# A change to a kernel

A Trainium2 kernel in raw Bass for eight cores. Each change is traced through the code before it is run; then its result is given, and at the end why.

## The inputs

From the reference program:

~~~python
kernel_name = 'mk_recurrent_d1_jaxref_2048_cb9241'
def setup_inputs(seed: int = 0):
    np.random.seed(seed)
    _w = jnp.asarray
    def _L0_attn_setup():
        import jax, jax.numpy as jnp
        import numpy as np
        B, L, DM, H, N = (4, 4096, 2048, 32, 128)
        HD = DM // H
        key = jax.random.key(seed)
        ks = jax.random.split(key, 6)
        x = jax.random.normal(ks[0], (B, L, DM), dtype=jnp.float32)
        Wx = jax.random.normal(ks[1], (DM, 2 * N + H), dtype=jnp.float32) * 0.02
        Wg = jax.random.normal(ks[2], (DM, DM), dtype=jnp.float32) * 0.02
        bg = jnp.zeros((DM,), dtype=jnp.float32)
        Wo = jax.random.normal(ks[3], (DM, DM), dtype=jnp.float32) * 0.02
        A = -1.0 + 0.1 * jax.random.normal(ks[4], (H, N), dtype=jnp.float32)
        Dp = jnp.ones((H,), dtype=jnp.float32)
        return {'x': x, 'Wx': Wx, 'Wg': Wg, 'bg': bg, 'Wo': Wo, 'A': A, 'Dp': Dp}
    _L0_attn_in = _L0_attn_setup()
    def _L0_ffn_setup():
        import jax, jax.numpy as jnp
        import numpy as np
        DIM = 2048
        INNER = 8192
        EPS_RMS = 1e-06
        EPS_Q = 1e-05
        def simple_rms_norm(x, dim):
            rms = jnp.sqrt(jnp.mean(x * x, axis=-1, keepdims=True) + EPS_RMS)
            return x / rms * dim ** (-0.5)
        def activation_quant(x):
            scale = 127.0 / jnp.clip(jnp.max(jnp.abs(x), axis=-1, keepdims=True), EPS_Q)
            return jnp.clip(jnp.round(x * scale), -128, 127) / scale
        def weight_quant(w):
            return jnp.sign(w) * jnp.mean(jnp.abs(w))
        def bit_linear(x, w, b, dim_in):
            x_norm = simple_rms_norm(x, dim_in)
            x_q = activation_quant(x_norm)
            w_q = weight_quant(w)
            return jnp.einsum('bsd,od->bso', x_q, w_q) + b
        key = jax.random.key(seed)
        k1, k2, k3, k4, k5 = jax.random.split(key, 5)
        bound1 = 1.0 / np.sqrt(DIM)
        bound2 = 1.0 / np.sqrt(INNER)
        return {'x': jax.random.normal(k1, (4, 2048, DIM), dtype=jnp.float32), 'w1': jax.random.uniform(k2, (INNER, DIM), jnp.float32, -bound1, bound1), 'b1': jax.random.uniform(k3, (INNER,), jnp.float32, -bound1, bound1), 'w2': jax.random.uniform(k4, (DIM, INNER), jnp.float32, -bound2, bound2), 'b2': jax.random.uniform(k5, (DIM,), jnp.float32, -bound2, bound2)}
    _L0_ffn_in = _L0_ffn_setup()
    _d = {
        "L0_attn_x": _L0_attn_in["x"],
        "L0_attn_Wx": _L0_attn_in["Wx"],
        "L0_attn_Wg": _L0_attn_in["Wg"],
        "L0_attn_bg": _L0_attn_in["bg"],
        "L0_attn_Wo": _L0_attn_in["Wo"],
        "L0_attn_A": _L0_attn_in["A"],
        "L0_attn_Dp": _L0_attn_in["Dp"],
        "L0_ffn_w1": _L0_ffn_in["w1"],
        "L0_ffn_b1": _L0_ffn_in["b1"],
        "L0_ffn_w2": _L0_ffn_in["w2"],
        "L0_ffn_b2": _L0_ffn_in["b2"],
    }
    _x0 = _d["L0_attn_x"]
    _d["L0_attn_x"] = jax.random.normal(jax.random.fold_in(jax.random.key(seed), 1), (4, 2048, 2048), dtype=_x0.dtype)
    del _x0
    return _d
~~~

## The kernel

This version passes the check below. Parts that the changes do not touch are left out, as marked.

~~~python
import numpy as np
import ml_dtypes
from contextlib import ExitStack
import concourse.bass as bass
import concourse.mybir as mybir
from concourse.bass_utils import run_bass_kernel_spmd
F32 = mybir.dt.float32
BF16 = mybir.dt.bfloat16
I32 = mybir.dt.int32
AF = mybir.ActivationFunctionType
ALU = mybir.AluOpType
AX = mybir.AxisListType
B_, T, D = 4, 2048, 2048
H, N, HD = 32, 128, 64
INNER = 8192
TOWN = 1024
NCORES = 8
SQD = float(np.sqrt(D))
MAGIC = 12582912.0
def build_program():
    nc = bass.Bass("TRN2", target_bir_lowering=False)
    def dram(name, shape, dt, kind="ExternalInput"):
        return nc.dram_tensor(name, shape, dt, kind=kind).ap()
# ... lines 24 to 33 left out
    w2_hbm = dram("w2blk", [64, 128, 2048], F32)
# ... lines 35 to 41 left out
    S2_hbm = dram("S2sc", [24, 128, 512], F32, "Internal")
    s_hbm = dram("ssc", [32, 128, 512], F32, "Internal")
    al2_hbm = dram("al2sc", [1, 128], F32, "Internal")
    EARLY = [[(0, 0)], [(0, 1)], [(1, 0), (1, 1), (0, 2)], [(1, 2), (0, 3), (1, 3)],
             [(2, 0), (2, 1), (0, 4), (1, 4)], [(2, 2), (2, 3), (0, 5), (1, 5)],
             [(2, 4), (2, 5), (0, 6), (1, 6)], [(2, 6), (0, 7), (1, 7), (2, 7)]]
    NE = sum(len(tile) for tile in EARLY)
    GROUPS = [g for tile in EARLY for g in tile] + [(ib, t) for ib in range(3, 16) for t in range(8)]
    BLOCK_END = [max(n for n, g in enumerate(GROUPS) if g[0] == ib) + 1 for ib in range(16)]
    def early_groups(L):
        first = sum(len(g) for g in EARLY[:L])
        return range(first, first + len(EARLY[L]))
    def sign_of(n):
        return 4 * (n // 8 + 1) + (n % 8) // 2 if n % 2 == 0 and n // 8 < 15 else None
    def resum_of(n):
        return (n - 65) // 4 if n >= 65 and n % 4 == 1 else None
    def own_turn(n):
        return n - 32 if 32 <= n < 40 else None
    def other_factors_of(n):
        if n in (32, 36):
            return 8 + (n - 32) // 4
        return 10 + (n - 44) // 2 if 44 <= n < 56 and n % 2 == 0 else None
    def other_turn(n):
        return 8 + (n - 41) // 2 if 41 <= n < 56 and n % 2 else None
    def turn_of(n):
        return own_turn(n) if own_turn(n) is not None else other_turn(n)
    def proj_step(n):
        return n - 56 if 56 <= n < 60 else None
    U0 = 61
    def unit_of(n):
        return n - U0 if U0 <= n < U0 + 64 else None
    def weigh_of(n):
        return (n - U0 - 4) // 2 if n >= U0 + 4 and (n - U0) % 2 == 0 else None
    def ysum_of(n):
        return (n - U0 - 6) // 2 if n >= U0 + 6 and (n - U0) % 2 == 0 else None
# ... lines 77 to 85 left out
    PLACE1 = {q: i for i, (q, sg, _) in enumerate(ORDER1) if sg}
    REPLACE1 = {q: i for i, (q, sg, _) in enumerate(ORDER1) if not sg}
    ORDER2 = []
    for q in range(64):
        ORDER2.append((q, True, q < 48))
        if 16 <= q < 48 and q % 2:
            ORDER2.append((48 + (q - 16) // 2, False, True))
    SIGNS2 = [sum(s for _, s, _ in ORDER2[:i + 1]) for i in range(len(ORDER2))]
    SUMS2 = [sum(a for _, _, a in ORDER2[:i + 1]) for i in range(len(ORDER2))]
    PLACE2 = {q: i for i, (q, sign, _) in enumerate(ORDER2) if sign}
    LAST_SUM = max(i for i in range(len(ORDER2)) if ORDER2[i][2])
    def sums_upto(q):
        return [i for i in range(PLACE2[q] + 1) if ORDER2[i][2]]
    def f2_tile_end(db, t):
        return 8 * (16 * db + 15) + t + 1 if db < 3 else 8 * 60 + 4 * (t + 1)
    with ExitStack() as ctx:
        base = nc.sbuf_base
        base = (base + 31) // 32 * 32
        def sb(name, at, cols, dt):
            return nc.alloc_sbuf_tensor_at(name, [128, cols], dt, offset=base + at)
        KB = 1024
# ... lines 107 to 114 left out
        a1col = sb("a1col", 1664, 24, F32)
        alphas = sb("alphas", 1760, 96, F32)
        aw1 = sb("aw1", 2176, 128, F32)
# ... lines 118 to 157 left out
        w2f = [sb(f"w2f{i}", (6 + 8 * i) * KB, 2048, F32) for i in range(3)]
        sg2 = [sb(f"sg2_{i}", at * KB, 2048, BF16) for i, at in enumerate((30, 34, 102, 106))]
        b2B = [sb(f"b2B{i}", (118 + 2 * i) * KB, 512, F32) for i in range(2)]
        al2B = sb("al2B", 3584, 128, F32)
        zb8 = [sb(f"zb8_{i}", (126 + 2 * i) * KB, 512, F32) for i in range(8)]
        zb = [sb(f"zb{i}", at * KB, 512, F32) for i, at in enumerate((110, 112, 114, 116, 122, 124))]
        sin = [sb(f"sin{i}", (126 + 2 * i) * KB, 512, F32) for i in range(4)]
        xin = [sb(f"xin{i}", (134 + 2 * i) * KB, 512, F32) for i in range(4)]
        sin8 = [sb(f"sin8_{i}", (6 + 2 * i) * KB, 512, F32) for i in range(8)]
        xin8 = [sb(f"xin8_{i}", (22 + 2 * i) * KB, 512, F32) for i in range(4)]
        pm = ctx.enter_context(nc.psum_tensor("pm", [128, 4096], F32))
        pmb = pm.bitcast(BF16)
        def S(name):
            return ctx.enter_context(nc.semaphore(name))
# ... lines 172 to 203 left out
        sgn2, abs2, f2_done = S("sgn2"), S("abs2"), S("f2_done")
        ev2_dve, ev2_act = S("ev2_dve"), S("ev2_act")
        S2_out = [S(f"S2_out{i}") for i in range(8)]
        al2_v, al2_out, al2_in = S("al2_dve"), S("al2_out"), S("al2_in")
        b2_in = [S(f"b2_in{i}") for i in range(2)]
        z_in = [S(f"z_in{i}") for i in range(6)]
        s_in = [S(f"s_in{i}") for i in range(4)]
        xf_in = [S(f"xf_in{i}") for i in range(4)]
        s8_in, x8_in = [S(f"s8_in{i}") for i in range(8)], [S(f"x8_in{i}") for i in range(8)]
        fz_done, si_done, ms_done, ax_done = S("fz_done"), S("si_done"), S("ms_done"), S("ax_done")
        o_out = [S(f"o_out{i}") for i in range(6)]
        block = ctx.enter_context(nc.Block())
        def bank(b):
            return pm[:, b * 512:(b + 1) * 512]
        def bank_bf(b):
            return pmb[:, b * 1024:(b + 1) * 1024]
        def w2_ready(i):
            first = PLACE2[48]
            if i < first:
                return w2_in[i % 3], 16 * (i // 3 + 1)
            return w2p_in[i % 3], 16 * ((i - first) // 3 + 1)
        def s_place(v):
            return sin[v % 4] if v < 24 else sin8[v - 24]
        def x_place(v):
            return xin[v % 4] if v < 24 else xin8[v - 24] if v < 28 else xin[v - 28]
        def s_ready(v):
            return (s_in[v % 4], 16 * (v // 4 + 1)) if v < 24 else (s8_in[v - 24], 16)
        def x_ready(v):
            return (xf_in[v % 4], 16 * (v // 4 + 1)) if v < 24 else (x8_in[v - 24], 16)
        def gate_banks(c):
            return pm[:, 3072:4096] if c % 2 else pm[:, 0:1024]
        def spread_banks(c):
            return pm[:, 2048:3072] if c % 2 else pm[:, 1024:2048]
        def sl_of(ib):
            return sl[ib] if ib < 4 else sl[ib % 2]
        def xl_ready(L):
            if L < 3:
                return xh_in[L], 16
            if L < 8:
                return xo_in[L % 3], 16 * (L // 3)
            return x_in[L % 2], 16 * ((L - 8) // 2 + 1)
        def x_tile(L):
            return xo[L % 3] if L < 8 else xt[L % 2]
        def normed_tile(L):
            return xno[L] if L < 8 else xnb[L % 2]
        def w1_ready(i):
            return w1_in[i % 3], 16 * (i // 3 + 1)
        def wo_of(t):
            return range((0, 10, 18, 25, 32)[min(t, 4)], (10, 18, 25, 32, 32)[min(t, 4)])
        def wo_bank(u):
            return bank((0, 1, 2, 3, 6, 7)[u % 6])
        def by_chunks(dst, i, half):
            return dst.rearrange("p (k t) -> p k t", k=16)[:, 8 * half:8 * half + 8, i * 128:(i + 1) * 128]
        def src_bank(b):
            return bank_bf(b).rearrange("p (k t) -> p k t", k=8)
        @block.sync
        def _(e):
# ... lines 261 to 282 left out
                        e.wait_ge(q2_done, 8 * (t - 1) + 2 * c + 2)
                    e.dma_start(out=row[:, c * 2048:(c + 1) * 2048].rearrange("p (b i) -> p b i", b=4),
                                in_=S1_hbm[t, 4 * c:4 * c + 4].rearrange("b p i -> p b i")).then_inc(row_in[c], 16)
            e.wait_ge(z_done, 32)
            def b2_load(db):
                e.dma_start(out=b2B[db % 2][:], in_=b2B_hbm[:, db * 512:(db + 1) * 512]).then_inc(b2_in[db % 2], 16)
            def final_loads(v):
                db, t = v // 8, v % 8
                if v in (8, 16):
                    e.wait_ge(fz_done, v)
                    b2_load(db + 1)
                if v == 0:
                    for i in range(8):
                        e.wait_ge(S2_out[i], 16 * 3)
                if db < 3:
                    if v >= 6:
                        e.wait_ge(o_out[v % 6], 16 * (v // 6))
                    e.dma_start(out=zb[v % 6][:], in_=S2_hbm[v]).then_inc(z_in[v % 6], 16)
                    if v >= 4:
                        e.wait_ge(ms_done, v - 3)
                elif v == 24:
                    e.wait_ge(sgn2, 64)
                e.dma_start(out=s_place(v)[:], in_=s_hbm[v]).then_inc(s_ready(v)[0], 16)
                if 4 <= v < 24:
                    e.wait_ge(ax_done, v - 3)
                if v == 28:
                    e.wait_ge(ax_done, 24)
                e.dma_start(out=x_place(v)[:],
                            in_=x_hbm[TOWN + t * 128:TOWN + (t + 1) * 128, db * 512:(db + 1) * 512]
                            ).then_inc(x_ready(v)[0], 16)
            def store_out(v):
                e.wait_ge(ax_done, v + 1)
                e.dma_start(out=out_hbm[(v % 8) * 128:(v % 8 + 1) * 128, (v // 8) * 512:(v // 8 + 1) * 512],
                            in_=zb[v % 6][:]).then_inc(o_out[v % 6], 16)
            for i in range(PLACE2[48]):
                if i >= 3:
                    e.wait_ge(sgn2, SIGNS2[i - 3])
                    e.wait_ge(abs2, SUMS2[i - 3])
                e.dma_start(out=w2f[i % 3][:], in_=w2_hbm[ORDER2[i][0]]).then_inc(w2_in[i % 3], 16)
                if i == 8:
                    e.wait_ge(q2_done, 64)
                    for j in range(3):
                        e.wait_ge(s_out[j], 16 * (11, 11, 10)[j])
                    b2_load(0)
                    b2_load(1)
            for v in range(32):
                final_loads(v)
                if v >= 3:
                    store_out(v - 3)
            for v in range(29, 32):
                store_out(v)
            for b in range(6):
                e.wait_ge(o_out[b], 16 * (6 if b < 2 else 5))
        @block.scalar
        def _(e):
            for dst, src in ((eyeb, eyeb_hbm), (At, At_hbm), (Dpc, Dpc_hbm), (bgc, bgc_hbm), (onehot, onehot_hbm)):
                e.dma_start(out=dst[:], in_=src).then_inc(const_in, 16)
            e.dma_start(out=maskc[:64], in_=maskc_hbm).then_inc(const_in, 16)
            def sign1(q):
                ib, i = q // 4, PLACE1[q]
                if q % 4 == 0 and ib >= 4:
                    e.wait_ge(f1_done, BLOCK_END[ib - 4 if ib < 6 else ib - 2])
                e.wait_ge(*w1_ready(i))
                e.activation(out=sl_of(ib)[:, (q % 4) * 2048:(q % 4 + 1) * 2048], in_=w1f[i % 3][:],
                             func=AF.Sign).then_inc(sgn1, 1)
            def resum(q):
                i = REPLACE1[q]
                e.wait_ge(*w1_ready(i))
                e.activation(out=w1f[i % 3][:], in_=w1f[i % 3][:], func=AF.Abs,
                             accum_out=aw1[:, q:q + 1]).then_inc(resum1, 1)
            def store1(n):
                ib, t = GROUPS[n]
                e.wait_ge((ev1_dve, ev1_act)[n % 2], n // 2 + 1)
                e.dma_start(out=S1_hbm[t, ib], in_=ev1[n % 4][:]).then_inc(s1_out[n % 4], 16)
            def evict1(n):
                if n % 2:
                    e.wait_ge(f1_done, n + 1)
                    if n >= 4:
                        e.wait_ge(s1_out[n % 4], 16 * (n // 4))
                    e.activation(out=ev1[n % 4][:], in_=bank(n % 4), func=AF.Copy).then_inc(ev1_act, 1)
                    store1(n - 1)
                    store1(n)
            def normed(L):
                o = 24 * (L % 2)
                e.wait_ge(nb_done, L + 1)
                if L >= 10:
                    e.wait_ge(tr_done, 2 * (L - 1))
                elif L >= 8:
                    e.wait_ge(v_done, 8)
                    e.wait_ge(xn_done, 8)
                e.activation(out=normed_tile(L)[:], in_=x_tile(L)[:], func=AF.Identity, scale=ls[:, o + 10:o + 11],
                             bias=ls[:, o + 12:o + 13]).then_inc(xn_done, 1)
            def evict_xn(L):
                if L == 0:
                    e.wait_ge(f1_done, max(BLOCK_END[2:4]))
                if L == 8:
                    e.wait_ge(tr_done, 16)
                e.wait_ge(tr_done, 2 * L + 1)
                e.activation(out=by_chunks(xnT_ow if L < 8 else xnT_ot, L % 8, 0), in_=src_bank(4),
                             func=AF.Copy).then_inc(evx_a, 1)
# ... lines 383 to 412 left out
            def unit(r):
                h, d, a = r // 2, d_t[r % 6], a_t[r % 3]
                e.wait_ge(dm_done, r + 1)
                e.activation(out=d[:], in_=d[:], func=AF.Ln, bias=1.0).then_inc(ln_done, 1)
                e.wait_ge(ln_done, r + 1)
                if r >= 3:
                    e.wait_ge(sc_done, r - 2)
                e.activation(out=a[:], in_=d[:], func=AF.Exp, scale=At[:, h:h + 1]).then_inc(ex_done, 1)
                e.wait_ge(ex_done, r + 1)
                e.activation(out=d[:], in_=d[:], func=AF.Square).then_inc(dd_done, 1)
            for n in range(NE, 128):
                L, p, r = other_factors_of(n), proj_step(n), unit_of(n)
# ... lines 425 to 439 left out
            for c in range(16):
                e.wait_ge(pg_done, c + 1)
                if c >= 1:
                    e.wait_ge(yf_done, c)
                e.activation(out=gt[:], in_=gate_banks(c), func=AF.Sigmoid, bias=bgc[:, c:c + 1]).then_inc(gt_done, 1)
            def wo_evict(u):
                e.wait_ge(wo_done, u + 1)
                if u >= 3:
                    e.wait_ge(s_out[u % 3], 16 * (u // 3))
                e.activation(out=sev[u % 3][:], in_=wo_bank(u), func=AF.Copy).then_inc(sev_done, 1)
                e.wait_ge(sev_done, u + 1)
                e.dma_start(out=s_hbm[u], in_=sev[u % 3][:]).then_inc(s_out[u % 3], 16)
            for t in range(8):
                us = list(wo_of(t))
                for c in range(4):
                    n = 4 * t + c
                    rc = row[:, c * 2048:(c + 1) * 2048]
                    e.wait_ge(z_done, n + 1)
                    e.activation(out=rc, in_=rc, func=AF.Gelu).then_inc(ge_done, 1)
                for c in range(4):
                    n = 4 * t + c
                    e.wait_ge(ge_done, n + 1)
                    if n >= 1:
                        e.wait_ge(sq2_done, n)
                    if c == 0 and t >= 1:
                        e.wait_ge(hst, 6 * t)
                    if c == 0 and t == 4:
                        e.wait_ge(wo_done, 32)
                    e.activation(out=k2T[t][:, 0:2048], in_=row[:, c * 2048:(c + 1) * 2048], func=AF.Square,
                                 accum_out=hs[:, c:c + 1]).then_inc(sq2_done, 1)
                if t == 7:
                    for q in range(2):
                        e.wait_ge(w2_in[q], 16)
                        e.activation(out=sg2[q][:], in_=w2f[q][:], func=AF.Sign).then_inc(sgn2, 1)
                for u in us:
                    wo_evict(u)
# ... lines 476 to 485 left out
                for p in range(8):
                    n = 8 * t + p
                    e.wait_ge(tp_done, n + 1)
                    e.activation(out=k2T[t][:, p * 1024:(p + 1) * 1024], in_=bank_bf(4 + n % 2), func=AF.Copy).then_inc(tev_done, 1)
            def silu(v):
                e.wait_ge(fz_done, v + 1)
                e.activation(out=zb[v % 6][:], in_=zb[v % 6][:], func=AF.Silu).then_inc(si_done, 1)
            for db in range(4):
                for q in range(16 * db + 3, min(64, 16 * db + 19)) if db else range(2, 19):
                    i = PLACE2[q]
                    e.wait_ge(*w2_ready(i))
                    if q < 4:
                        e.wait_ge(q2_done, 64)
                    else:
                        e.wait_ge(f2_done, 8 * (q - 3))
                    e.activation(out=sg2[q % 4][:], in_=w2f[i % 3][:], func=AF.Sign).then_inc(sgn2, 1)
                    if q >= 53:
                        for v in (2 * (q - 53), 2 * (q - 53) + 1):
                            silu(v)
                if db < 3:
                    for t in range(1, 8, 2):
                        v = 8 * db + t
                        e.wait_ge(f2_done, f2_tile_end(db, t))
                        if v >= 8:
                            e.wait_ge(S2_out[v % 8], 16 * (v // 8))
                        else:
                            for i in range(2):
                                e.wait_ge(s_out[i], 16 * 11)
                        e.activation(out=zb8[v % 8][:], in_=bank(t), func=AF.Copy).then_inc(ev2_act, 1)
            for v in range(22, 32):
                silu(v)
        @block.vector
        def _(e):
            ns = 0
            e.memset(onesf[:], 1.0).then_inc(ones_set, 1)
            def abs_sum1(q):
                i = PLACE1[q]
                e.wait_ge(*w1_ready(i))
                e.reduce_sum(out=aw1[:, q:q + 1], in_=w1f[i % 3][:], axis=AX.X, apply_absolute_value=True).then_inc(abs1, 1)
            def evict1(n):
                if n % 2 == 0:
                    e.wait_ge(f1_done, n + 1)
                    if n >= 4:
                        e.wait_ge(s1_out[n % 4], 16 * (n // 4))
                    e.tensor_copy(ev1[n % 4][:], bank(n % 4)).then_inc(ev1_dve, 1)
            def evict_xn(L):
                e.wait_ge(tr_done, 2 * L + 2)
                if L == 0:
                    e.wait_ge(f1_done, max(BLOCK_END[2:4]))
                e.tensor_copy(by_chunks(xnT_ow if L < 8 else xnT_ot, L % 8, 1), src_bank(5)).then_inc(evx_d, 1)
            def moments(L):
                o = 24 * (L % 2)
                e.wait_ge(*xl_ready(L))
                for j in range(4):
                    e.bn_stats(out=bnb[:, 6 * j:6 * j + 6], in_=x_tile(L)[:, j * 512:(j + 1) * 512]).then_inc(bn_done, 1)
                e.wait_ge(bn_done, 5 * L + 4)
                if L >= 2:
                    e.wait_ge(xn_done, L - 1)
                e.bn_aggr(out=ls[:, o + 4:o + 6], in_=bnb[:]).then_inc(bn_done, 1)
                e.wait_ge(bn_done, 5 * L + 5)
            for L in range(8):
                o = 24 * (L % 2)
                def c_(i, w=1):
                    return ls[:, o + i:o + i + w]
                def evict_early(halves):
                    ev = [n for n in early_groups(L - 1) if n % 2 == 0] if L else []
                    for n in ev[:1] if halves == 0 else ev[1:]:
                        evict1(n)
                moments(L)
                e.tensor_scalar(out=c_(7), in0=c_(5), scalar1=1e-5, scalar2=None, op0=ALU.add).then_inc(pin_done, 1)
                e.tensor_scalar(out=c_(8), in0=c_(5), scalar1=1.0 + 1e-6, scalar2=1e-11, op0=ALU.mult,
                                op1=ALU.add).then_inc(pin_done, 1)
                e.reduce_max(out=c_(2), in_=x_tile(L)[:], axis=AX.X).then_inc(mm_done, 1)
                e.wait_ge(pw_done, L + 1)
                e.scalar_tensor_tensor(out=c_(12), in0=c_(4), scalar=-1.0, in1=c_(10), op0=ALU.mult,
# ... lines 561 to 590 left out
            def other_factors(L):
                o = 24 * (L % 2)
                moments(L)
                e.tensor_scalar(out=ls[:, o + 7:o + 8], in0=ls[:, o + 5:o + 6], scalar1=1e-5, scalar2=None,
                                op0=ALU.add).then_inc(pin_done, 1)
            def other_bias(L):
                o = 24 * (L % 2)
                e.wait_ge(pw_done, L + 1)
                e.scalar_tensor_tensor(out=ls[:, o + 12:o + 13], in0=ls[:, o + 4:o + 5], scalar=-1.0,
                                       in1=ls[:, o + 10:o + 11], op0=ALU.mult, op1=ALU.mult).then_inc(nb_done, 1)
            def project(p):
                idx = (2, 3, 0, 1)[p]
                c0 = idx * 512
                e.wait_ge(e_set, p + 1)
                e.tensor_copy(ehl[:64, c0:c0 + 512], etmp[:64]).then_inc(hi_set, 1)
                e.wait_ge(hi_set, p + 1)
                e.tensor_sub(ehl[32:64, c0:c0 + 512], etmp[32:64], ehl[32:64, c0:c0 + 512]).then_inc(lo_set, 1)
                if idx >= 2:
                    e.wait_ge(pC_done, p + 1)
                    e.tensor_copy(Cfm[:, p * 512:(p + 1) * 512], bank(6)).then_inc(C_set, 1)
            def product(r):
                if r == 0:
                    e.wait_ge(eB_set, 4)
                    e.wait_ge(pE_done, 4)
                if r >= 6:
                    if r % 2:
                        e.wait_ge(py_done, (r - 5) // 2)
                    else:
                        e.wait_ge(sc_done, r - 4)
                half = r % 2
                e.wait_ge(pu_done, r + 1)
                e.tensor_mul(d_t[r % 6][:], eB[:, half * TOWN:(half + 1) * TOWN], pm[:, 2048:3072]).then_inc(dm_done, 1)
            def scan(r):
                d = d_t[r % 6]
                e.wait_ge(ex_done, r + 1)
                e.wait_ge(dd_done, r + 1)
                if r % 2:
                    e.wait_ge(sc_done, r)
                e.tensor_tensor_scan(out=d[:], data0=a_t[r % 3][:], data1=d[:],
                                     initial=d_t[(r - 1) % 6][:, TOWN - 1:TOWN] if r % 2 else 0.0,
                                     op0=ALU.mult, op1=ALU.add).then_inc(sc_done, 1)
            def weigh(h):
                e.wait_ge(sc_done, 2 * h + 2)
                if h == 0:
                    e.wait_ge(C_set, 2)
                d = d_t[(2 * h + 1) % 6]
                e.tensor_mul(d[:], d[:], Cfm[:]).then_inc(yp_done, 1)
# ... lines 638 to 658 left out
            e.wait_ge(resum1, 16)
            e.reduce_sum(out=alphas[:, 82:83], in_=aw1[:, 0:64], axis=AX.X).then_inc(al_v, 1)
            e.wait_ge(py_done, 32)
            e.tensor_copy(yhl[:64], pm[:64, 3072:4096]).then_inc(yhi_set, 1)
# ... lines 663 to 670 left out
                e.wait_ge(sf_done, c + 1)
                e.wait_ge(gt_done, c + 1)
                e.tensor_mul(yfB[:, c * TOWN:(c + 1) * TOWN], sf[:], gt[:]).then_inc(yf_done, 1)
            e.wait_ge(al_p, 1)
            e.tensor_scalar(out=a1col[:, 0:8], in0=qsm[:, 64:72], scalar1=bank(4)[:, 0:1],
                            scalar2=1.0 / (127.0 * INNER * D * SQD), op0=ALU.mult, op1=ALU.mult).then_inc(al_v, 1)
            e.wait_ge(al_v, 2)
            e.wait_ge(b1_in, 16)
            for t in range(8):
# ... lines 680 to 684 left out
                for c in range(4):
                    e.wait_ge(ge_done, 4 * t + c + 1)
                    e.reduce_max(out=hs[:, 4 + c:5 + c], in_=row[:, c * 2048:(c + 1) * 2048], axis=AX.X,
                                 apply_absolute_value=True).then_inc(mx_done, 1)
                e.wait_ge(mx_done, 4 * t + 4)
                e.reduce_max(out=hs[:, 8:9], in_=hs[:, 4:8], axis=AX.X).then_inc(hst, 1)
                e.wait_ge(sq2_done, 4 * t + 4)
                e.reduce_sum(out=hs[:, 9:10], in_=hs[:, 0:4], axis=AX.X).then_inc(hst, 1)
                e.wait_ge(hst, 6 * t + 2)
                e.tensor_scalar(out=hs[:, 11:12], in0=hs[:, 9:10], scalar1=1.0, scalar2=1e-6 * INNER,
                                op0=ALU.mult, op1=ALU.add).then_inc(hst, 1)
                e.wait_ge(pw2_done, t + 1)
                e.tensor_scalar(out=a1col[:, 8 + t:9 + t], in0=hs[:, 8:9], scalar1=hs[:, 10:11], scalar2=1e-5,
                                op0=ALU.mult, op1=ALU.max).then_inc(hst, 1)
                e.wait_ge(hst, 6 * t + 4)
                e.reciprocal(out=hs[:, 12:13], in_=a1col[:, 8 + t:9 + t]).then_inc(hst, 1)
                e.wait_ge(hst, 6 * t + 5)
                e.tensor_scalar(out=hs[:, 13:14], in0=hs[:, 12:13], scalar1=127.0, scalar2=hs[:, 10:11],
# ... lines 703 to 715 left out
                            e.wait_ge(tp_done, n - 1)
                        e.tensor_scalar(out=k2c[p][:], in0=row[:, (2 * c + p) * 1024:(2 * c + p + 1) * 1024],
                                        scalar1=MAGIC, scalar2=None, op0=ALU.subtract).then_inc(q2_done, 1)
            done = 0
            for db in range(3):
                for i in sums_upto(16 * db + 18)[done:]:
                    q = ORDER2[i][0]
                    e.wait_ge(*w2_ready(i))
                    e.reduce_sum(out=aw1[:, 64 + q:65 + q], in_=w2f[i % 3][:], axis=AX.X,
                                 apply_absolute_value=True).then_inc(abs2, 1)
                    done += 1
                if db == 2:
                    e.wait_ge(abs2, 64)
                    e.reduce_sum(out=alphas[:, 81:82], in_=aw1[:, 64:128], axis=AX.X).then_inc(al2_v, 1)
                for t in range(0, 8, 2):
                    v = 8 * db + t
                    e.wait_ge(f2_done, f2_tile_end(db, t))
                    if v >= 8:
                        e.wait_ge(S2_out[v % 8], 16 * (v // 8))
                    else:
                        for i in range(2):
                            e.wait_ge(s_out[i], 16 * 11)
                    e.tensor_copy(zb8[v % 8][:], bank(t)).then_inc(ev2_dve, 1)
            e.wait_ge(al2_in, 16)
            e.reduce_sum(out=alphas[:, 83:84], in_=al2B[:], axis=AX.X).then_inc(al2_v, 1)
            e.wait_ge(al2_v, 2)
            e.tensor_scalar(out=a1col[:, 16:24], in0=a1col[:, 8:16], scalar1=alphas[:, 83:84],
                            scalar2=1.0 / (127.0 * INNER * D), op0=ALU.mult, op1=ALU.mult).then_inc(al2_v, 1)
            e.wait_ge(al2_v, 3)
            def times_s(v):
                e.wait_ge(si_done, v + 1)
                e.wait_ge(*s_ready(v))
                e.tensor_mul(zb[v % 6][:], zb[v % 6][:], s_place(v)[:]).then_inc(ms_done, 1)
            def plus_x(v):
                e.wait_ge(ms_done, v + 1)
                e.wait_ge(*x_ready(v))
                e.tensor_add(zb[v % 6][:], zb[v % 6][:], x_place(v)[:]).then_inc(ax_done, 1)
            for v in range(32):
                db, t = v // 8, v % 8
                e.wait_ge(b2_in[db % 2], 16 * (db // 2 + 1))
                if db < 3:
                    e.wait_ge(z_in[v % 6], 16 * (v // 6 + 1))
                    src = zb[v % 6][:]
                else:
                    e.wait_ge(f2_done, f2_tile_end(3, t))
                    e.wait_ge(o_out[v % 6], 16 * (v // 6))
                    src = bank(t)
                e.scalar_tensor_tensor(out=zb[v % 6][:], in0=src, scalar=a1col[:, 16 + t:17 + t],
                                       in1=b2B[db % 2][:], op0=ALU.mult, op1=ALU.add).then_inc(fz_done, 1)
                if v >= 1:
                    times_s(v - 1)
                if v >= 2:
                    plus_x(v - 2)
            times_s(31)
            plus_x(30)
            plus_x(31)
        @block.tensor
        def _(e):
            def group1(n):
                ib, t = GROUPS[n]
                if n >= 4:
                    e.wait_ge((ev1_dve, ev1_act)[n % 2], n // 2 - 1)
                if n < 32:
                    e.wait_ge(evk, 2 * (t + 1))
                for k in range(16):
                    if k % 4 == 0 and (n < NE or t == 0):
                        e.wait_ge(sgn1, 4 * ib + k // 4 + 1)
                    m = e.matmul(bank(n % 4), k1T[:, k * TOWN + t * 128:k * TOWN + (t + 1) * 128],
                                 sl_of(ib)[:, k * 512:(k + 1) * 512], start=(k == 0), stop=(k == 15))
                m.then_inc(f1_done, 1)
            def turn(L):
                e.wait_ge(xn_done, L + 1)
                for half in range(2):
                    if L >= 1:
                        e.wait_ge((evx_a, evx_d)[half], L)
                    for k in range(8 * half, 8 * half + 8):
                        m = e.transpose(bank_bf(4 + half)[:, (k % 8) * 128:(k % 8 + 1) * 128],
                                        normed_tile(L)[:, k * 128:(k + 1) * 128], eyeb[:])
                    m.then_inc(tr_done, 1)
# ... lines 795 to 829 left out
            def spread(r):
                h, half = r // 2, r % 2
                if r == 0:
                    e.wait_ge(lo_set, 4)
                    e.wait_ge(sel_in, 32)
                else:
                    e.wait_ge(dm_done, r)
                for tc in range(2):
                    m = e.matmul(bank(4 + tc), bsel[:64, h * 128:(h + 1) * 128],
                                 ehl[:64, half * TOWN + tc * 512:half * TOWN + (tc + 1) * 512], start=True, stop=True)
                m.then_inc(pu_done, 1)
            def y_sum(h):
                if h == 0:
                    e.wait_ge(eB_set, 4)
                    e.wait_ge(e_set, 4)
                e.wait_ge(yp_done, h + 1)
                for tc in range(2):
                    m = e.matmul(bank(6 + tc)[:64], onehot[:, 31 - h:95 - h],
                                 d_t[(2 * h + 1) % 6][:, tc * 512:(tc + 1) * 512], start=(h == 0), stop=(h == H - 1))
                m.then_inc(py_done, 1)
# ... lines 850 to 920 left out
            def group2(q, t):
                db, g = q // 16, q % 16
                if q == 0:
                    e.wait_ge(tev_done, 64)
                    e.wait_ge(sev_done, 32)
                elif g == 0:
                    e.wait_ge((ev2_dve, ev2_act)[t % 2], 4 * (db - 1) + t // 2 + 1)
                for c in range(4):
                    ic = 4 * g + c
                    m = e.matmul(bank(t), k2T[t][:, ic * 128:(ic + 1) * 128], sg2[q % 4][:, c * 512:(c + 1) * 512],
                                 start=(ic == 0), stop=(ic == 63))
                m.then_inc(f2_done, 1)
# ... lines 933 to 941 left out
        def _(e):
            def x_load(L):
                r0 = TOWN + L * 128 if L < 8 else (L - 8) * 128
                e.dma_start(out=x_tile(L)[:], in_=x_hbm[r0:r0 + 128, :]).then_inc(xl_ready(L)[0], 16)
# ... lines 946 to 972 left out
            def wg_load(c):
                e.dma_start(out=WgB[c % 3][:], in_=Wg_hbm[c]).then_inc(wg_in[c % 3], 16)
# ... lines 975 to 979 left out
            def wo_load(db):
                if db >= 2:
                    e.wait_ge(wo_done, 8 * (db - 1))
                e.dma_start(out=WoB[db % 2].rearrange("p (k c) -> p k c", k=16),
                            in_=Wo_hbm[:, db * 512:(db + 1) * 512].rearrange("(k p) c -> p k c", p=128)
                            ).then_inc(wo_in[db % 2], 16)
# ... lines 986 to 995 left out
            for t in range(8):
# ... lines 997 to 1000 left out
                if t == 0:
                    wo_load(3)
            def spill(db):
                for t in range(8):
                    v = 8 * db + t
                    e.wait_ge((ev2_dve, ev2_act)[t % 2], 4 * db + t // 2 + 1)
                    e.dma_start(out=S2_hbm[v], in_=zb8[v % 8][:]).then_inc(S2_out[v % 8], 16)
            def w2_load(i):
                e.wait_ge(sgn2, SIGNS2[i - 3])
                e.wait_ge(abs2, SUMS2[i - 3])
                e.dma_start(out=w2f[i % 3][:], in_=w2_hbm[ORDER2[i][0]]).then_inc(w2p_in[i % 3], 16)
            spill(0)
            spill(1)
            for q in range(48, 51):
                w2_load(PLACE2[q])
            e.wait_ge(al2_v, 1)
            e.dma_start(out=al2_hbm.rearrange("o p -> p o"), in_=alphas[:, 81:82]).then_inc(al2_out, 16)
            e.wait_ge(al2_out, 16)
            e.dma_start(out=al2B[:], in_=al2_hbm.broadcast_to([128, 128])).then_inc(al2_in, 16)
            spill(2)
            for q in range(51, 64):
                w2_load(PLACE2[q])
    return nc
def host_inputs(full):
# ... lines 1025 to 1032 left out
    A = np.asarray(full["L0_attn_A"], np.float32)
# ... lines 1034 to 1074 left out
def assemble(results):
    out = np.empty((B_, T, D), np.float32)
    for c in range(NCORES):
        b, gg = c // 2, c % 2
        out[b, gg * TOWN:(gg + 1) * TOWN, :] = results[c]["out"]
    return out
def kernel(**inputs):
    in_maps = host_inputs(inputs)
    nc = build_program()
    res = run_bass_kernel_spmd(nc, in_maps, core_ids=list(range(NCORES)))
    return assemble(res.results)
~~~

## The check

Each version is built for the chip and then run in the instruction-level simulator with its race detector on. The run must end, and the outputs must be finite and agree with the reference within bounds. A version can fail by a data race, a semaphore race, a deadlock, NaN or inf, wrong values, a read of memory that it has not written, or a refusal by the build. The simulator fills memory that was never written with NaN and refuses most reads of bytes that still belong to an earlier tile. The race detector takes semaphore waits and drains, with what follows from them, as order. Queue order serves between TensorE's matmuls and transposes, except in the row-tile case below; on another engine it does not order a compute instruction's write after an earlier compute instruction's read, whatever the distance. It also counts as data races, when nothing orders them, two engines on one PSUM bank and 32-partition quadrant, reads included; two matmuls from different row tiles of one tiling mode into one bank and quadrant; and two Pool instructions in which different Q7 cores both read or both write the same 16 partitions, the cores being counted from each operand's start partition. A wait on an engine's compute instruction covers its earlier compute instructions. Most reads of SBUF or PSUM bytes last written under another tensor's name are refused, padding included.

## Change 1, to the kernel above

~~~diff
--- before.py
+++ after.py
@@ -86,14 +86,14 @@
     PLACE1 = {q: i for i, (q, sg, _) in enumerate(ORDER1) if sg}
     REPLACE1 = {q: i for i, (q, sg, _) in enumerate(ORDER1) if not sg}
     ORDER2 = []
-    for q in range(64):
-        ORDER2.append((q, True, q < 48))
-        if 16 <= q < 48 and q % 2:
-            ORDER2.append((48 + (q - 16) // 2, False, True))
+    for q in range(32):
+        ORDER2.append((q, True, True))
+        if q % 2:
+            ORDER2.append((32 + q // 2, False, True))
+    ORDER2 += [(q, True, False) for q in range(32, 64)]
     SIGNS2 = [sum(s for _, s, _ in ORDER2[:i + 1]) for i in range(len(ORDER2))]
     SUMS2 = [sum(a for _, _, a in ORDER2[:i + 1]) for i in range(len(ORDER2))]
     PLACE2 = {q: i for i, (q, sign, _) in enumerate(ORDER2) if sign}
-    LAST_SUM = max(i for i in range(len(ORDER2)) if ORDER2[i][2])
     def sums_upto(q):
         return [i for i in range(PLACE2[q] + 1) if ORDER2[i][2]]
     def f2_tile_end(db, t):
@@ -160,9 +160,10 @@
         b2B = [sb(f"b2B{i}", (118 + 2 * i) * KB, 512, F32) for i in range(2)]
         al2B = sb("al2B", 3584, 128, F32)
         zb8 = [sb(f"zb8_{i}", (126 + 2 * i) * KB, 512, F32) for i in range(8)]
-        zb = [sb(f"zb{i}", at * KB, 512, F32) for i, at in enumerate((110, 112, 114, 116, 122, 124))]
-        sin = [sb(f"sin{i}", (126 + 2 * i) * KB, 512, F32) for i in range(4)]
-        xin = [sb(f"xin{i}", (134 + 2 * i) * KB, 512, F32) for i in range(4)]
+        w2e = [sb(f"w2e{i}", (38 + 8 * i) * KB, 2048, F32) for i in range(3)]
+        zb = [sb(f"zb{i}", at * KB, 512, F32) for i, at in enumerate((110, 112, 114))]
+        sin = [sb(f"sin{i}", at * KB, 512, F32) for i, at in enumerate((116, 122))]
+        xin = [sb(f"xin{i}", at * KB, 512, F32) for i, at in enumerate((124, 4))]
         sin8 = [sb(f"sin8_{i}", (6 + 2 * i) * KB, 512, F32) for i in range(8)]
         xin8 = [sb(f"xin8_{i}", (22 + 2 * i) * KB, 512, F32) for i in range(4)]
         pm = ctx.enter_context(nc.psum_tensor("pm", [128, 4096], F32))
@@ -206,30 +207,34 @@
         S2_out = [S(f"S2_out{i}") for i in range(8)]
         al2_v, al2_out, al2_in = S("al2_dve"), S("al2_out"), S("al2_in")
         b2_in = [S(f"b2_in{i}") for i in range(2)]
-        z_in = [S(f"z_in{i}") for i in range(6)]
-        s_in = [S(f"s_in{i}") for i in range(4)]
-        xf_in = [S(f"xf_in{i}") for i in range(4)]
+        z_in = [S(f"z_in{i}") for i in range(3)]
+        s_in = [S(f"s_in{i}") for i in range(2)]
+        xf_in = [S(f"xf_in{i}") for i in range(2)]
         s8_in, x8_in = [S(f"s8_in{i}") for i in range(8)], [S(f"x8_in{i}") for i in range(8)]
         fz_done, si_done, ms_done, ax_done = S("fz_done"), S("si_done"), S("ms_done"), S("ax_done")
-        o_out = [S(f"o_out{i}") for i in range(6)]
+        o_out = [S(f"o_out{i}") for i in range(3)]
+        o8_out = S("o8_out")
+        w2e_in, abs2e = [S(f"w2e_in{i}") for i in range(3)], S("abs2e")
         block = ctx.enter_context(nc.Block())
         def bank(b):
             return pm[:, b * 512:(b + 1) * 512]
         def bank_bf(b):
             return pmb[:, b * 1024:(b + 1) * 1024]
         def w2_ready(i):
-            first = PLACE2[48]
+            first = PLACE2[32]
             if i < first:
                 return w2_in[i % 3], 16 * (i // 3 + 1)
             return w2p_in[i % 3], 16 * ((i - first) // 3 + 1)
+        def z_place(v):
+            return zb[v % 3] if v < 24 else zb8[v - 24]
         def s_place(v):
-            return sin[v % 4] if v < 24 else sin8[v - 24]
+            return sin[v % 2] if v < 24 else sin8[v - 24]
         def x_place(v):
-            return xin[v % 4] if v < 24 else xin8[v - 24] if v < 28 else xin[v - 28]
+            return xin[v % 2] if v < 24 else xin8[v - 24] if v < 28 else (xin + sin)[v - 28]
         def s_ready(v):
-            return (s_in[v % 4], 16 * (v // 4 + 1)) if v < 24 else (s8_in[v - 24], 16)
+            return (s_in[v % 2], 16 * (v // 2 + 1)) if v < 24 else (s8_in[v - 24], 16)
         def x_ready(v):
-            return (xf_in[v % 4], 16 * (v // 4 + 1)) if v < 24 else (x8_in[v - 24], 16)
+            return (xf_in[v % 2], 16 * (v // 2 + 1)) if v < 24 else (x8_in[v - 24], 16)
         def gate_banks(c):
             return pm[:, 3072:4096] if c % 2 else pm[:, 0:1024]
         def spread_banks(c):
@@ -283,6 +288,11 @@
                         e.wait_ge(q2_done, 8 * (t - 1) + 2 * c + 2)
                     e.dma_start(out=row[:, c * 2048:(c + 1) * 2048].rearrange("p (b i) -> p b i", b=4),
                                 in_=S1_hbm[t, 4 * c:4 * c + 4].rearrange("b p i -> p b i")).then_inc(row_in[c], 16)
+                if t == 0:
+                    for j in range(16):
+                        if j >= 3:
+                            e.wait_ge(abs2e, j - 2)
+                        e.dma_start(out=w2e[j % 3][:], in_=w2_hbm[48 + j]).then_inc(w2e_in[j % 3], 16)
             e.wait_ge(z_done, 32)
             def b2_load(db):
                 e.dma_start(out=b2B[db % 2][:], in_=b2B_hbm[:, db * 512:(db + 1) * 512]).then_inc(b2_in[db % 2], 16)
@@ -291,20 +301,18 @@
                 if v in (8, 16):
                     e.wait_ge(fz_done, v)
                     b2_load(db + 1)
-                if v == 0:
-                    for i in range(8):
-                        e.wait_ge(S2_out[i], 16 * 3)
                 if db < 3:
-                    if v >= 6:
-                        e.wait_ge(o_out[v % 6], 16 * (v // 6))
-                    e.dma_start(out=zb[v % 6][:], in_=S2_hbm[v]).then_inc(z_in[v % 6], 16)
-                    if v >= 4:
-                        e.wait_ge(ms_done, v - 3)
+                    e.wait_ge(S2_out[v % 8], 16 * (db + 1))
+                    if v >= 3:
+                        e.wait_ge(o_out[v % 3], 16 * (v // 3))
+                    e.dma_start(out=zb[v % 3][:], in_=S2_hbm[v]).then_inc(z_in[v % 3], 16)
+                    if v >= 2:
+                        e.wait_ge(ms_done, v - 1)
                 elif v == 24:
                     e.wait_ge(sgn2, 64)
                 e.dma_start(out=s_place(v)[:], in_=s_hbm[v]).then_inc(s_ready(v)[0], 16)
-                if 4 <= v < 24:
-                    e.wait_ge(ax_done, v - 3)
+                if 2 <= v < 24:
+                    e.wait_ge(ax_done, v - 1)
                 if v == 28:
                     e.wait_ge(ax_done, 24)
                 e.dma_start(out=x_place(v)[:],
@@ -313,8 +321,8 @@
             def store_out(v):
                 e.wait_ge(ax_done, v + 1)
                 e.dma_start(out=out_hbm[(v % 8) * 128:(v % 8 + 1) * 128, (v // 8) * 512:(v // 8 + 1) * 512],
-                            in_=zb[v % 6][:]).then_inc(o_out[v % 6], 16)
-            for i in range(PLACE2[48]):
+                            in_=z_place(v)[:]).then_inc(o_out[v % 3] if v < 24 else o8_out, 16)
+            for i in range(PLACE2[32]):
                 if i >= 3:
                     e.wait_ge(sgn2, SIGNS2[i - 3])
                     e.wait_ge(abs2, SUMS2[i - 3])
@@ -325,14 +333,19 @@
                         e.wait_ge(s_out[j], 16 * (11, 11, 10)[j])
                     b2_load(0)
                     b2_load(1)
-            for v in range(32):
+            for v in range(24):
                 final_loads(v)
-                if v >= 3:
-                    store_out(v - 3)
-            for v in range(29, 32):
+                if v >= 2:
+                    store_out(v - 2)
+            store_out(22)
+            store_out(23)
+            for v in range(24, 32):
+                final_loads(v)
+            for v in range(24, 32):
                 store_out(v)
-            for b in range(6):
-                e.wait_ge(o_out[b], 16 * (6 if b < 2 else 5))
+            for b in range(3):
+                e.wait_ge(o_out[b], 16 * 8)
+            e.wait_ge(o8_out, 16 * 8)
         @block.scalar
         def _(e):
             for dst, src in ((eyeb, eyeb_hbm), (At, At_hbm), (Dpc, Dpc_hbm), (bgc, bgc_hbm), (onehot, onehot_hbm)):
@@ -461,6 +474,8 @@
                     e.wait_ge(ge_done, n + 1)
                     if n >= 1:
                         e.wait_ge(sq2_done, n)
+                    if c == 0 and t == 0:
+                        e.wait_ge(abs2e, 16)
                     if c == 0 and t >= 1:
                         e.wait_ge(hst, 6 * t)
                     if c == 0 and t == 4:
@@ -489,7 +504,7 @@
                     e.activation(out=k2T[t][:, p * 1024:(p + 1) * 1024], in_=bank_bf(4 + n % 2), func=AF.Copy).then_inc(tev_done, 1)
             def silu(v):
                 e.wait_ge(fz_done, v + 1)
-                e.activation(out=zb[v % 6][:], in_=zb[v % 6][:], func=AF.Silu).then_inc(si_done, 1)
+                e.activation(out=z_place(v)[:], in_=z_place(v)[:], func=AF.Silu).then_inc(si_done, 1)
             for db in range(4):
                 for q in range(16 * db + 3, min(64, 16 * db + 19)) if db else range(2, 19):
                     i = PLACE2[q]
@@ -499,9 +514,8 @@
                     else:
                         e.wait_ge(f2_done, 8 * (q - 3))
                     e.activation(out=sg2[q % 4][:], in_=w2f[i % 3][:], func=AF.Sign).then_inc(sgn2, 1)
-                    if q >= 53:
-                        for v in (2 * (q - 53), 2 * (q - 53) + 1):
-                            silu(v)
+                    if 36 <= q < 60:
+                        silu(q - 36)
                 if db < 3:
                     for t in range(1, 8, 2):
                         v = 8 * db + t
@@ -512,7 +526,7 @@
                             for i in range(2):
                                 e.wait_ge(s_out[i], 16 * 11)
                         e.activation(out=zb8[v % 8][:], in_=bank(t), func=AF.Copy).then_inc(ev2_act, 1)
-            for v in range(22, 32):
+            for v in range(24, 32):
                 silu(v)
         @block.vector
         def _(e):
@@ -671,6 +685,9 @@
                 e.wait_ge(sf_done, c + 1)
                 e.wait_ge(gt_done, c + 1)
                 e.tensor_mul(yfB[:, c * TOWN:(c + 1) * TOWN], sf[:], gt[:]).then_inc(yf_done, 1)
+                e.wait_ge(w2e_in[c % 3], 16 * (c // 3 + 1))
+                e.reduce_sum(out=aw1[:, 112 + c:113 + c], in_=w2e[c % 3][:], axis=AX.X,
+                             apply_absolute_value=True).then_inc(abs2e, 1)
             e.wait_ge(al_p, 1)
             e.tensor_scalar(out=a1col[:, 0:8], in0=qsm[:, 64:72], scalar1=bank(4)[:, 0:1],
                             scalar2=1.0 / (127.0 * INNER * D * SQD), op0=ALU.mult, op1=ALU.mult).then_inc(al_v, 1)
@@ -716,17 +733,7 @@
                             e.wait_ge(tp_done, n - 1)
                         e.tensor_scalar(out=k2c[p][:], in0=row[:, (2 * c + p) * 1024:(2 * c + p + 1) * 1024],
                                         scalar1=MAGIC, scalar2=None, op0=ALU.subtract).then_inc(q2_done, 1)
-            done = 0
-            for db in range(3):
-                for i in sums_upto(16 * db + 18)[done:]:
-                    q = ORDER2[i][0]
-                    e.wait_ge(*w2_ready(i))
-                    e.reduce_sum(out=aw1[:, 64 + q:65 + q], in_=w2f[i % 3][:], axis=AX.X,
-                                 apply_absolute_value=True).then_inc(abs2, 1)
-                    done += 1
-                if db == 2:
-                    e.wait_ge(abs2, 64)
-                    e.reduce_sum(out=alphas[:, 81:82], in_=aw1[:, 64:128], axis=AX.X).then_inc(al2_v, 1)
+            def spill(db):
                 for t in range(0, 8, 2):
                     v = 8 * db + t
                     e.wait_ge(f2_done, f2_tile_end(db, t))
@@ -736,6 +743,21 @@
                         for i in range(2):
                             e.wait_ge(s_out[i], 16 * 11)
                     e.tensor_copy(zb8[v % 8][:], bank(t)).then_inc(ev2_dve, 1)
+            def abs_sum2(i):
+                q = ORDER2[i][0]
+                e.wait_ge(*w2_ready(i))
+                e.reduce_sum(out=aw1[:, 64 + q:65 + q], in_=w2f[i % 3][:], axis=AX.X,
+                             apply_absolute_value=True).then_inc(abs2, 1)
+            first = len(sums_upto(18))
+            for i in sums_upto(18):
+                abs_sum2(i)
+            spill(0)
+            for i in sums_upto(32)[first:]:
+                abs_sum2(i)
+            e.wait_ge(abs2, 48)
+            e.wait_ge(abs2e, 16)
+            e.reduce_sum(out=alphas[:, 81:82], in_=aw1[:, 64:128], axis=AX.X).then_inc(al2_v, 1)
+            spill(1)
             e.wait_ge(al2_in, 16)
             e.reduce_sum(out=alphas[:, 83:84], in_=al2B[:], axis=AX.X).then_inc(al2_v, 1)
             e.wait_ge(al2_v, 2)
@@ -745,22 +767,24 @@
             def times_s(v):
                 e.wait_ge(si_done, v + 1)
                 e.wait_ge(*s_ready(v))
-                e.tensor_mul(zb[v % 6][:], zb[v % 6][:], s_place(v)[:]).then_inc(ms_done, 1)
+                e.tensor_mul(z_place(v)[:], z_place(v)[:], s_place(v)[:]).then_inc(ms_done, 1)
             def plus_x(v):
                 e.wait_ge(ms_done, v + 1)
                 e.wait_ge(*x_ready(v))
-                e.tensor_add(zb[v % 6][:], zb[v % 6][:], x_place(v)[:]).then_inc(ax_done, 1)
+                e.tensor_add(z_place(v)[:], z_place(v)[:], x_place(v)[:]).then_inc(ax_done, 1)
             for v in range(32):
                 db, t = v // 8, v % 8
+                if v == 15:
+                    spill(2)
                 e.wait_ge(b2_in[db % 2], 16 * (db // 2 + 1))
                 if db < 3:
-                    e.wait_ge(z_in[v % 6], 16 * (v // 6 + 1))
-                    src = zb[v % 6][:]
+                    e.wait_ge(z_in[v % 3], 16 * (v // 3 + 1))
+                    src = zb[v % 3][:]
                 else:
                     e.wait_ge(f2_done, f2_tile_end(3, t))
-                    e.wait_ge(o_out[v % 6], 16 * (v // 6))
+                    e.wait_ge(S2_out[t], 16 * 3)
                     src = bank(t)
-                e.scalar_tensor_tensor(out=zb[v % 6][:], in0=src, scalar=a1col[:, 16 + t:17 + t],
+                e.scalar_tensor_tensor(out=z_place(v)[:], in0=src, scalar=a1col[:, 16 + t:17 + t],
                                        in1=b2B[db % 2][:], op0=ALU.mult, op1=ALU.add).then_inc(fz_done, 1)
                 if v >= 1:
                     times_s(v - 1)
@@ -1010,13 +1034,15 @@
                 e.wait_ge(abs2, SUMS2[i - 3])
                 e.dma_start(out=w2f[i % 3][:], in_=w2_hbm[ORDER2[i][0]]).then_inc(w2p_in[i % 3], 16)
             spill(0)
-            spill(1)
-            for q in range(48, 51):
+            for q in range(32, 35):
                 w2_load(PLACE2[q])
             e.wait_ge(al2_v, 1)
             e.dma_start(out=al2_hbm.rearrange("o p -> p o"), in_=alphas[:, 81:82]).then_inc(al2_out, 16)
             e.wait_ge(al2_out, 16)
             e.dma_start(out=al2B[:], in_=al2_hbm.broadcast_to([128, 128])).then_inc(al2_in, 16)
+            spill(1)
+            for q in range(35, 51):
+                w2_load(PLACE2[q])
             spill(2)
             for q in range(51, 64):
                 w2_load(PLACE2[q])
~~~

### Trace

**Step 1. Hunks in order.**
- ORDER2: 32 sign-and-sum blocks, sum-only visits of blocks 32 to 47, then sign-only blocks 32 to 63. LAST_SUM goes.
- Buffers: new `w2e` at 38, 46, 54 KB. `zb` shrinks to 3, `sin` to 2 (116, 122 KB), `xin` to 2 (124, 4 KB).
- Semaphores: `z_in`, `o_out` 3 each; `s_in`, `xf_in` 2 each; new `o8_out`, `w2e_in`, `abs2e`.
- Places: `z_place` uses `zb8` from v=24; the split in `w2_ready` is PLACE2[32].
- Sync: 16 `w2e` loads after the t=0 row loads; a per-tile S2_out wait; the final loop split at v=24.
- Scalar: an abs2e wait before k2T[0]; silu(q-36) for q in 36..59, then 24..31.
- Vector: `w2e` sums in the c loop; spill(0), spill(1), spill(2) at v=15; the final loop renamed.
- Pool: the order of loads and spills.

**Step 2. ORDER2 and its counts.** Index 3k is block 2k, 3k+1 is block 2k+1, 3k+2 is the sum of 32+k. So PLACE2[32] = 48, and 48 entries sum. `aw1[:, 64+q]` covers columns 64 to 111, and `aw1[:, 112 + c]` covers 112 to 127 from w2_hbm[48+j], so 64:128 is filled before `alphas[:, 81:82]`, after `wait_ge(abs2, 48)` and `wait_ge(abs2e, 16)`. Slot i=48 waits SIGNS2[45]=31 and SUMS2[45]=46, which are the readers of index 45. i=51 waits SIGNS2[48]=33. The 16*((i-48)//3+1) value fits one w2p_in per slot. The counts hold.

**Step 3. w2e.** j=3 waits abs2e 1, the reader of j=0; j=15 waits 13, the reader of j=12. Vector waits w2e_in[c%3] at 16*(c//3+1), and each load is ordered after the preceding sum of its slot. Scalar's k2T[0] write waits abs2e 16. Who held 38 to 62 KB earlier, and what the t=0 row load waits on, lie in omitted lines (118 to 157, 261 to 282). If that row load waited on a late yf_done there would be a cycle, but nothing printed says so. This stays open.

**Step 4. First phases, looking for a cycle.** Vector does sums_upto(18), 28 sums (indices 0 to 27), before spill(0). Sync's load 27 waits index 24 (sign count 17, sum count 25). Scalar signs through q=18 before its own spill; sign 18 waits f2_done 120, groups through q=14. No later group is needed. Then Vector takes indices 28 to 47, Pool does spill(0), blocks 32 to 34, al2, spill(1). `al2_v` 1 comes before Vector's spill(1), and Vector's `al2_in` wait comes after it, served by Pool before Pool's spill(1). No cycle.

**Step 5. The spill at v=15.** Vector stops before fz(15), having issued fz(14), times_s(13), plus_x(12). Scalar reaches its db=2 evictions after q=50, whose silu(14) needs fz_done 15, which is fz(14). It is already issued. times_s(13) needs silu(13), at q=49, before. Pool's blocks 35 to 50 precede its spill(2), and i=66 waits SIGNS2[63]=48, sign of q=47. Groups 32 to 47 need those signs and, at q=32, the db=1 evictions, which both engines make earlier. Tensor's q=48 waits db=2 evictions, which both engines make. This closes.

**Step 6. The rings for v below 24.** final_loads(2): the z load precedes `wait_ge(ms_done, 1)`, which is times_s(0) in trip 1; then the x load waits ax_done 1, plus_x(0) in trip 2, after fz(2) and times_s(1), both fed. final_loads(3) waits o_out[0] 16, from store_out(0) issued after final_loads(2). x for v=3 waits ax_done 2, plus_x(1) in trip 3: fz(3) has z, times_s(2) has s. At v=23 the same: x waits ax_done 22, plus_x(21), trip 23. z_in, s_in and xf_in each have one load outstanding, ordered through their readers. S2_out[v%8] is ordered since the next spill's eviction waits the former store. v=16's fz_done 16 is met after spill(2). Good.

**Step 7. The seam at v=24.** Does the new sync order feed Vector? Sync's lines after the loop (which ends with store_out(21)):
`store_out(22)`, `store_out(23)`, then `for v in range(24, 32): final_loads(v)`.
store_out(23) begins with `e.wait_ge(ax_done, v + 1)`, so ax_done 24, meaning plus_x(23).
Vector, trip 24: fz(24) waits f2_done 484 and S2_out[0] 48, both reachable; times_s(23); plus_x(22), so ax_done 23 and store_out(22) goes.
Trip 25: fz(25); then `if v >= 1: times_s(v - 1)` is times_s(24); only then `if v >= 2: plus_x(v - 2)` is plus_x(23).
times_s(24) waits `e.wait_ge(*s_ready(v))`, which for 24 is (s8_in[0], 16). The only increment is the s load in final_loads(24), which sync issues after store_out(23).
So sync waits for plus_x(23), which Vector issues after times_s(24), which waits for a load behind sync's wait. Is s8_in[0] raised elsewhere? s_ready(v) maps only v=24 to it. Is ax_done raised elsewhere? Only plus_x raises it in printed lines; 24 trips of plus_x are needed and 23 have run. The old loop issued final_loads(v) before store_out(v-3), so its load of 24 was never behind ax_done 24. Here the cycle closes on every schedule.

**Step 8. The rest.** xin8/sin8 over w2f: `wait_ge(sgn2, 64)` orders the last readers. v=28 to 31 use xin and sin after ax_done 24, covering their last reads. z_place 24+ over zb8 waits S2_out[t] 48. These close. xin[1] at 4 KB begins where al2B ends (3584+512); former tenants of 4 to 6 KB are in omitted lines.

**Step 9. Weighing.** The cycle between store_out(23) on sync and times_s(24) on Vector is certain. The open questions about old tenants of 38 to 62 KB and 4 KB are only possible faults. The forecast is a hang in the last quarter of the final pass, with ax_done at 23 and s8_in[0] at 0.

Verdict before the run: it deadlocks (chance of passing: 3 in 100).

### Result

The version deadlocked.

~~~text
DeadlockException: Deadlock detected!
simulate(): machine quiescent with 5 timeline(s) still parked — deadlock:
  Core 0: DVE waits for SP, SP waits for DVE.
  Core 0: DVE is stuck at I-5025 (EventSemaphore, just before kernel.py:770): s8_in0 (Sem223) is 0 and must be >= 16. SP I-892 (DMACopy, kernel.py:313) would add 16, but comes 3 instructions after I-889, where SP is stuck.
  Core 0: SP is stuck at I-889 (EventSemaphore, just before kernel.py:323): ax_done (Sem242) is 23 and must be >= 24. DVE I-5029 (TensorTensor, kernel.py:774) would add 1, but comes 4 instructions after I-5025, where DVE is stuck; 8 more instructions would add to it.
  Core 0: PE is stuck at I-12613 (EventSemaphore, just after kernel.py:954): barrier_Pool_Activation_PE_DVE_SP_release (Sem97) is 0 and must be >= 1. PL I-12620 (EventSemaphore) would add 4, but comes 1 instruction after I-12619, where PL is stuck.
  Core 0: ACT is stuck at I-2936 (EventSemaphore, just before kernel.py:507): fz_done (Sem239) is 26 and must be >= 27. DVE I-5033 (TensorScalarPtr, kernel.py:787) would add 1, but comes 8 instructions after I-5025, where DVE is stuck; 5 more instructions would add to it.
  Core 0: PL is stuck at I-12619 (EventSemaphore, just after kernel.py:1035): barrier_Pool_Activation_PE_DVE_SP_gather (Sem96) is 1 and must be >= 4. ACT I-12610 (Drain, just after kernel.py:507) would add 1, but comes 13 instructions after I-2936, where ACT is stuck; 2 more instructions would add to it.
~~~

## Trying a fix

Step 7 found this cycle. SP at I-889 is `store_out(23)`, wanting ax_done 24 with 23 reached; DVE at I-5025 is `times_s(24)`, wanting s8_in0 at 16. SP I-892, `final_loads(24)`, must be issued ahead of that store.

~~~diff
--- before.py
+++ after.py
@@ -339,8 +339,7 @@
                     store_out(v - 2)
             store_out(22)
-            store_out(23)
             for v in range(24, 32):
                 final_loads(v)
-            for v in range(24, 32):
+            for v in range(23, 32):
                 store_out(v)
             for b in range(3):
~~~

The loads for 24 to 27 wait only for sgn2 64, whose signs need silu(23) at most, so times_s(24) and plus_x(23) run. That gives the ax_done 24 which final_loads(28) wants after its s load. Each o_out still gets eight stores and o8_out eight. Remaining risk: former tenants of 38 to 62 KB and of xin[1] at 4 KB, set in left-out lines, or a wrong value that the hang hid. Chance of passing: 84 in 100.

The patched version passed the check.

The run confirms that the cycle is gone and that no second fault lay behind it in the simulator; the patched version was not run on a chip. The patch cures the fault. It gives up the early issue of `store_out(23)`, which now stands behind all eight last load pairs and their wait on sgn2 64. Placing that store just after `final_loads(24)` would also break the cycle. The forecast's doubt about former tenants rested on left-out lines.

## Why change 1 failed

The rule, from the code and the message: instructions behind an unmet wait on one queue are not reached, so two queues that each hold the other's increment behind such a wait both stop. In the passing kernel `final_loads(v)` came before `store_out(v - 3)`, so load 24 never stood behind ax_done 24. A chip would hang as well: the Trainium skill's page on debugging hangs lists unsatisfiable semaphore waits as a cause.

The trace in hindsight. Step 7 decided it, and the message bears it out. Step 3 left the former tenants of 38 to 62 KB and the t=0 row load's earlier waits open, and step 8 those of 4 to 6 KB, all resting on left-out lines. The patched version keeps these placements and loads and passes, so the check found no fault there.

To carry over. When a software-pipelined load and store loop is split at a seam, check the consumer's lagging stages there too: the wait of a store for an old tile's result must not stand before a load that the consumer needs before it produces that result.
